# Weight-quantisation schedule: units regrouped over the first two step groups, prologue work reordered between ScalarE, VectorE and GpSimd

A Trainium2 kernel in raw Bass, reviewed for correctness before it was run.

## The reference

~~~python
import numpy as np
import jax
import jax.numpy as jnp
def _softmax(x, axis=-1):
    return jax.nn.softmax(x, axis=axis)
def _gelu(x):
    return jax.nn.gelu(x, approximate=True)
def _silu(x):
    return jax.nn.silu(x)
def _sigmoid(x):
    return jax.nn.sigmoid(x)
def _layernorm(x, axis=-1, eps=1e-05):
    m = jnp.mean(x, axis=axis, keepdims=True)
    v = jnp.var(x, axis=axis, keepdims=True)
    return (x - m) / jnp.sqrt(v + eps)
def _scatter_add(tgt, idx, src, axis=0):
    return tgt.at[idx].add(src)
def _segment_sum(src, seg, n):
    return jax.ops.segment_sum(src, seg, n)
kernel_name = 'mk_adaln_ffn_d1_seqx_r8_eb8bde'
def setup_inputs(seed: int=0):
    np.random.seed(seed)
    _w = jnp.asarray
    def _rec_inputs():
        import jax
        import jax.numpy as jnp
        _rk = jax.random.key(seed)
        x = -1.394e-06 + 0.9999 * jax.random.normal(jax.random.fold_in(_rk, 1), (128, 32, 256), jnp.float32)
        _lenS = 32 - jax.random.randint(jax.random.fold_in(_rk, 7), (128,), 0, max(1, 32 // 4) + 1, jnp.int32)
        _lenS2 = 32 - jax.random.randint(jax.random.fold_in(_rk, 8), (128,), 0, max(1, 32 // 4) + 1, jnp.int32)
        cond_2048 = -0.00499425 + 1.0058 * jax.random.normal(jax.random.fold_in(_rk, 11), (128, 256), jnp.float32)
        return (x, cond_2048)
    x, cond_2048 = _rec_inputs()
    def _L0_cond_setup():
        import jax, jax.numpy as jnp
        import numpy as np
        B, T, D = (16, 128, 256)
        key = jax.random.key(seed)
        k0, k1, k2, k3 = jax.random.split(key, 4)
        scale = 1.0 / np.sqrt(D)
        return {'initial_state': jax.random.normal(k0, (B, D), jnp.float32), 'inputs': jax.random.normal(k1, (B, T, D), jnp.float32), 'W_ih': jax.random.normal(k2, (D, 3 * D), jnp.float32) * scale, 'W_hh': jax.random.normal(k3, (D, 3 * D), jnp.float32) * scale, 'b_ih': jnp.zeros((3 * D,), jnp.float32), 'b_hh': jnp.zeros((3 * D,), jnp.float32)}
    _L0_cond_all = _L0_cond_setup()
    _L0_cond_in = {k: v for k, v in _L0_cond_all.items() if k in ('W_ih', 'W_hh', 'b_ih', 'b_hh')}
    del _L0_cond_all
    def _L0_ffn_setup():
        import jax, jax.numpy as jnp
        import numpy as np
        GROUP_SIZE = 64
        def ternary_quant(w_fp32, g=GROUP_SIZE):
            w = w_fp32.astype(jnp.bfloat16)
            w_g = w.reshape(-1, g)
            scale = jnp.clip(jnp.mean(jnp.abs(w_g), axis=-1, keepdims=True), 1e-08, None)
            q = jnp.clip(jnp.round(w_g / scale), -1, 1)
            w_hat = (q * scale).reshape(w.shape)
            return w + jax.lax.stop_gradient(w_hat - w)
        def rms_norm(x):
            eps = jnp.finfo(x.dtype).eps.astype(jnp.float32)
            xf = x.astype(jnp.float32)
            inv = jax.lax.rsqrt(jnp.mean(xf * xf, axis=-1, keepdims=True) + eps)
            return (xf * inv).astype(x.dtype)
        key = jax.random.key(seed)
        k1, k2, k3 = jax.random.split(key, 3)
        B, S, D = (2, 256, 256)
        H = 4 * D
        x = jax.random.normal(k1, (B, S, D), dtype=jnp.float32).astype(jnp.bfloat16)
        w_gate_up = jax.random.normal(k2, (2 * H, D), dtype=jnp.float32) * 0.02
        w_proj = jax.random.normal(k3, (D, H), dtype=jnp.float32) * 0.02
        return {'x': x, 'w_gate_up': w_gate_up, 'w_proj': w_proj}
    _L0_ffn_all = _L0_ffn_setup()
    _L0_ffn_in = {k: v for k, v in _L0_ffn_all.items() if k in ('w_gate_up', 'w_proj')}
    del _L0_ffn_all
    return {'x': x, 'cond_2048': cond_2048, 'L0_cond_W_ih': _L0_cond_in['W_ih'], 'L0_cond_W_hh': _L0_cond_in['W_hh'], 'L0_cond_b_ih': _L0_cond_in['b_ih'], 'L0_cond_b_hh': _L0_cond_in['b_hh'], 'L0_ffn_w_gate_up': _L0_ffn_in['w_gate_up'], 'L0_ffn_w_proj': _L0_ffn_in['w_proj']}
def reference(x, cond_2048, L0_cond_W_ih, L0_cond_W_hh, L0_cond_b_ih, L0_cond_b_hh, L0_ffn_w_gate_up, L0_ffn_w_proj):
    import jax
    import jax.numpy as jnp
    def _L0_cond_ref(initial_state, inputs, W_ih, W_hh, b_ih, b_hh):
        import jax, jax.numpy as jnp
        import numpy as np
        B, T, D = (16, 128, 256)
        def cell(h, x):
            gi = x @ W_ih + b_ih
            gh = h @ W_hh + b_hh
            i_r, i_z, i_n = jnp.split(gi, 3, axis=-1)
            h_r, h_z, h_n = jnp.split(gh, 3, axis=-1)
            r = jax.nn.sigmoid(i_r + h_r)
            z = jax.nn.sigmoid(i_z + h_z)
            n = jnp.tanh(i_n + r * h_n)
            h_new = (1.0 - z) * n + z * h
            return (h_new, h_new)
        xs = jnp.swapaxes(inputs, 0, 1)
        _, hs = jax.lax.scan(cell, initial_state, xs)
        return jnp.swapaxes(hs, 0, 1)
    def _L0_ffn_ref(x, w_gate_up, w_proj):
        import jax, jax.numpy as jnp
        import numpy as np
        GROUP_SIZE = 64
        def ternary_quant(w_fp32, g=GROUP_SIZE):
            w = w_fp32.astype(jnp.bfloat16)
            w_g = w.reshape(-1, g)
            scale = jnp.clip(jnp.mean(jnp.abs(w_g), axis=-1, keepdims=True), 1e-08, None)
            q = jnp.clip(jnp.round(w_g / scale), -1, 1)
            w_hat = (q * scale).reshape(w.shape)
            return w + jax.lax.stop_gradient(w_hat - w)
        def rms_norm(x):
            eps = jnp.finfo(x.dtype).eps.astype(jnp.float32)
            xf = x.astype(jnp.float32)
            inv = jax.lax.rsqrt(jnp.mean(xf * xf, axis=-1, keepdims=True) + eps)
            return (xf * inv).astype(x.dtype)
        wq_gu = ternary_quant(w_gate_up)
        gu = jnp.einsum('bsd,hd->bsh', x, wq_gu)
        gate, up = jnp.split(gu, 2, axis=-1)
        h = jax.nn.silu(gate) * up
        hn = rms_norm(h)
        wq_p = ternary_quant(w_proj)
        return jnp.einsum('bsh,dh->bsd', hn, wq_p)
    x = x + _L0_ffn_ref(_L0_cond_ref(cond_2048, x, L0_cond_W_ih, L0_cond_W_hh, L0_cond_b_ih, L0_cond_b_hh), L0_ffn_w_gate_up, L0_ffn_w_proj)
    return x
_drawn_inputs = setup_inputs
def setup_inputs(seed=0):
    import zlib
    import numpy as np
    out = dict(_drawn_inputs(seed))
    spreads = {'L0_cond_b_ih': (0.0, 0.1), 'L0_cond_b_hh': (0.0, 0.1)}
    factors = {}
    for name, (base, spread) in spreads.items():
        noise = np.random.default_rng([zlib.crc32(name.encode()), seed]).standard_normal(out[name].shape)
        drawn = base * np.exp(spread * noise) if base else spread * noise
        out[name] = jnp.asarray(drawn.astype(out[name].dtype))
    for name, factor in factors.items():
        out[name] = (out[name] * factor).astype(out[name].dtype)
    return out
~~~

## The kernel before

This version passed the check below.

~~~python
from contextlib import ExitStack
import concourse.bass as bass
from concourse import mybir
ALU = mybir.AluOpType
ACT = mybir.ActivationFunctionType
F32 = mybir.dt.float32
F32R = mybir.dt.float32r
BF16 = mybir.dt.bfloat16
P = 128
KD = 2
GS = 4
QG = 64
EPS = 2.0 ** -23
RING = 4
PE_BEFORE = [["C6", "G0", "in", "C7", "S"], ["G2", "U2", "in", "D0"],
             ["G4", "U4", "in", "D2"], ["G6", "U6", "in", "G7", "U7"]]
PE_AFTER = [["U0", "n", "G1", "U1"], ["n", "G3", "U3", "D1"], ["n", "G5", "U5", "D3"], ["n", "D4", "D5"]]
PE_ALONE = ["G0", "C6", "U0", "C7", "S", "G1", "U1", "G2", "U2", "D0", "G3", "U3", "D1", "G4", "U4", "D2",
            "G5", "U5", "D3", "G6", "U6", "D4", "G7", "U7", "D5", "D6", "D7", "T"]
def f32(ap):
    return ap.bitcast(F32)
def gru_ffn(nc, x, cond, w_ih, w_hh, b_ih, b_hh, w_gate_up, w_proj, out):
    B, T, D = x.shape
    H = w_proj.shape[1]
    HT = H // P
    NG = T // GS
    G3 = 3 * D
    BR = 64
    assert B == P and D == KD * P and HT == 8 and w_gate_up.shape[0] == 2 * H and GS == 4
    with ExitStack() as ctx:
        def sb(name, shape, dt=F32):
            return ctx.enter_context(nc.sbuf_tensor(name, shape, dt))
        def psum(name, shape):
            return ctx.enter_context(nc.psum_tensor(name, shape, F32))
        def sem(name):
            return ctx.enter_context(nc.semaphore(name))
        ps_rz = psum("ps_rz", [P, 512])
        ps_n = psum("ps_n", [P, 512])
        ps_gate = psum("ps_gate", [P, 2, 512])
        ps_up = psum("ps_up", [P, 512])
        ps_out = psum("ps_out", [P, GS, D])
        ps_tr = psum("ps_tr", [P, KD, 2, P])
        x_all = sb("x_all", [P, T, D])
        x_in = sb("x_in", [P, 2, D])
        xT_hi = sb("xT_hi", [P, 2, KD, P], F32R)
        xT_lo = sb("xT_lo", [P, 2, KD, P], F32R)
        wi = sb("wi", [P, KD, G3])
        wh = sb("wh", [P, KD, G3])
        wi_hi = sb("wi_hi", [P, KD, G3], F32R)
        wi_lo = sb("wi_lo", [P, KD, G3], F32R)
        wh_hi = sb("wh_hi", [P, KD, G3], F32R)
        wh_lo = sb("wh_lo", [P, KD, G3], F32R)
        b_raw = sb("b_raw", [P, 2, 2 * D])
        bias = sb("bias", [P, 1024], F32R)
        pick = sb("pick", [P, P], F32R)
        ident = sb("ident", [P, P])
        ones = sb("ones", [P, 1])
        table = sb("table", [P, 1])
        rz = sb("rz", [P, 2 * D])
        r_hn = sb("r_hn", [P, D])
        n_pre = sb("n_pre", [P, D])
        n_act = sb("n_act", [P, D])
        omz = sb("omz", [P, D])
        zh = sb("zh", [P, D])
        omz_n = sb("omz_n", [P, D])
        h_nat = sb("h_nat", [P, 2, D])
        new_hi = sb("new_hi", [P, KD, GS - 1, P], F32R)
        new_lo = sb("new_lo", [P, KD, GS - 1, P], F32R)
        grp_hi = sb("grp_hi", [P, KD, GS, P], F32R)
        grp_lo = sb("grp_lo", [P, KD, GS, P], F32R)
        wgu = sb("wgu", [P, 2 * HT, D])
        wpj = sb("wpj", [P, KD, H])
        wguT = sb("wguT", [P, KD, 2 * H], F32R)
        wpT = sb("wpT", [P, HT, D], F32R)
        q_abs = sb("q_abs", [P, 2, 512], BF16)
        q_sign = sb("q_sign", [P, 2, 512], BF16)
        q_mean = sb("q_mean", [P, 2, 512], BF16)
        q_scale = sb("q_scale", [P, 2, 512], BF16)
        q_keep = sb("q_keep", [P, 2, 512], BF16)
        q_sk = sb("q_sk", [P, 2, 512], BF16)
        q_ones = sb("q_ones", [P, P], BF16)
        sg = sb("sg", [P, 2, 512])
        gsg = sb("gsg", [P, 2, 512])
        hid = sb("hid", [P, 2, 512])
        hid_hi = sb("hid_hi", [P, RING, 512], F32R)
        hid_lo = sb("hid_lo", [P, RING, 512], F32R)
        hid_sq = sb("hid_sq", [P, 2, 512])
        sq_sum = sb("sq_sum", [P, 512])
        ms = sb("ms", [P, GS])
        inv = sb("inv", [P, GS])
        minus_half = sb("minus_half", [P, GS])
        o_st = sb("o_st", [P, GS, D])
        b_row = sg[:].rearrange("p a c -> p (a c)")
        b_hi = gsg[:].rearrange("p a c -> p (a c)").bitcast(F32R)
        q_diff, q_mag = (o_st[:, 2 * i:2 * i + 2, :].rearrange("p a c -> p (a c)").bitcast(BF16)
                         .rearrange("p (a c) -> p a c", a=2) for i in range(2))
        ld_x0, ld_xr, ld_c, ld_wi, ld_wh, ld_b = (sem(n) for n in
                                                  ("ld_x0", "ld_xr", "ld_c", "ld_wi", "ld_wh", "ld_b"))
        ld_w = [sem(f"ld_w{i}") for i in range(5)]
        zeroed, consts = sem("zeroed"), sem("consts")
        wi_hi_ok, wi_ok, wh_hi_ok, wh_ok = sem("wi_hi_ok"), sem("wi_ok"), sem("wh_hi_ok"), sem("wh_ok")
        b_sum_ok, b_hi_ok, bias_hi_ok, bias_lo_ok = (sem(n) for n in
                                                     ("b_sum_ok", "b_hi_ok", "bias_hi_ok", "bias_lo_ok"))
        q_tr, q_sum = sem("q_tr"), sem("q_sum")
        q_abs_ok, q_sign_ok, q_mean_ok = sem("q_abs_ok"), sem("q_sign_ok"), sem("q_mean_ok")
        q_scale_ok, q_keep_ok, q_sk_ok, q_w_ok = (sem(n) for n in
                                                  ("q_scale_ok", "q_keep_ok", "q_sk_ok", "q_w_ok"))
        q_diff_ok, q_mag_ok = sem("q_diff_ok"), sem("q_mag_ok")
        rz_sum, n_sum, hT, xT = sem("rz_sum"), sem("n_sum"), sem("hT"), sem("xT")
        x_in_ok, rz_ok, n_ok, h_hi, x_hi = (sem(n) for n in ("x_in_ok", "rz_ok", "n_ok", "h_hi", "x_hi"))
        r_hn_ok, n_pre_ok, zh_ok, omz_n_ok, h_ok, h_lo, x_lo = (
            sem(n) for n in ("r_hn_ok", "n_pre_ok", "zh_ok", "omz_n_ok", "h_ok", "h_lo", "x_lo"))
        grp_hi_ok, grp_lo_ok = sem("grp_hi_ok"), sem("grp_lo_ok")
        gate, up = sem("gate"), sem("up")
        sg_ok, hid_hi_ok, hid_sq_ok = sem("sg_ok"), sem("hid_hi_ok"), sem("hid_sq_ok")
        gsg_ok, hid_ok, hid_lo_ok = sem("gsg_ok"), sem("hid_ok"), sem("hid_lo_ok")
        sq_added = sem("sq_added")
        down, sq_tok, ms_ok, inv_ok, o_ok, stored = (
            sem(n) for n in ("down", "sq_tok", "ms_ok", "inv_ok", "o_ok", "stored"))
        def up_bank(G, j):
            return ps_rz if isinstance(G, int) and G == NG - 1 and j % 2 else ps_up
        def state(hi_lo, s):
            new, grp = (new_hi, grp_hi) if hi_lo == "hi" else (new_lo, grp_lo)
            return new[:, :, s, :] if s < GS - 1 else grp[:, :, s, :]
        units = [("gu", k, r) for r in (0, HT) for k in range(KD)]
        units += [("gu", k, r) for r in (4, HT + 4) for k in range(KD)]
        units += [("pj", 0, j) for j in range(0, HT, 2)]
        NU = len(units)
        unit_load = {0: 0, HT: 1, 4: 2, HT + 4: 3}
        prep_units = {0: [(2, 3), (4, 5), (6,), (7,)], 1: [(8, 9, 10), (11,), (), ()]}
        FIRST_LATE = 8
        def q_w_bank(u):
            return ps_gate[:, u % 2] if u < FIRST_LATE else ps_out[:, 0:2, :].rearrange("p a d -> p (a d)")
        def q_sum_bank(u):
            i = 2 * (u % 2) if u < FIRST_LATE else 2
            return ps_out[:, i:i + 2, :].rearrange("p a d -> p (a d)")
        def unit_dst(u):
            kind, k, r = units[u]
            if kind == "gu":
                return wguT[:, k, r * P:(r + 4) * P]
            return wpT[:, r:r + 2, :].rearrange("p j d -> p (j d)")
        block = ctx.enter_context(nc.Block())
        @block.sync
        def _(sp):
            gu = w_gate_up.rearrange("(r p) d -> p r d", p=P)
            def load_gate_up(i):
                r = (0, HT, 4, HT + 4)[i]
                sp.dma_start(wgu[:, r:r + 4, :], gu[:, r:r + 4, :]).then_inc(ld_w[i], 16)
            load_gate_up(0)
            sp.dma_start(h_nat[:, 1, :], cond).then_inc(ld_c, 16)
            for i, b in enumerate((b_ih, b_hh)):
                row = b.rearrange("(o n) -> o n", o=1).to_broadcast([BR, G3])
                sp.dma_start(b_raw[0:BR, i, :], row[:, 0:2 * D]).then_inc(ld_b, 16)
                sp.dma_start(b_row[0:BR, (2 + i) * D:(3 + i) * D], row[:, 2 * D:G3]).then_inc(ld_b, 16)
            sp.dma_start(wi[:], w_ih.rearrange("(k p) n -> p k n", p=P)).then_inc(ld_wi, 16)
            sp.dma_start(x_all[:, 0:GS, :], x[:, 0:GS, :]).then_inc(ld_x0, 16)
            sp.dma_start(wh[:], w_hh.rearrange("(k p) n -> p k n", p=P)).then_inc(ld_wh, 16)
            for i in range(1, 4):
                load_gate_up(i)
            sp.dma_start(wpj[:], w_proj.rearrange("(k p) h -> p k h", p=P)).then_inc(ld_w[4], 16)
            sp.dma_start(x_all[:, GS:T, :], x[:, GS:T, :]).then_inc(ld_xr, 16)
            def store(G):
                sp.wait_ge(o_ok, G + 1)
                sp.dma_start(out[:, bass.ts(G, GS), :], o_st[:]).then_inc(stored, 16)
            with sp.Fori(0, NG) as G:
                store(G)
            sp.wait_ge(stored, 16 * NG)
        @block.gpsimd
        def _(pool):
            nc.gpsimd.memset(ident[:], 0.0).then_inc(zeroed, 1)
            nc.gpsimd.memset(f32(pick[:]), 0.0).then_inc(zeroed, 1)
            nc.gpsimd.memset(f32(bias[:]), 0.0).then_inc(zeroed, 1)
            nc.gpsimd.memset(q_ones[:], 0.0).then_inc(zeroed, 1)
            pool.wait_ge(zeroed, 4)
            nc.gpsimd.affine_select(out=ident[:], in_=ident[:], compare_op=ALU.not_equal, fill=1.0,
                                    base=0, pattern=[[-1, P]], channel_multiplier=1).then_inc(consts, 1)
            nc.gpsimd.memset(ones[:], 1.0).then_inc(consts, 1)
            nc.gpsimd.memset(minus_half[:], -0.5).then_inc(consts, 1)
            parts = [f32(pick[row:row + 1, :]) for row in (0, 32)]
            parts += [q_ones[h * QG:(h + 1) * QG, h * QG:(h + 1) * QG] for h in range(P // QG)]
            for n, part in enumerate(parts):
                pool.wait_ge(consts, 3 + n)
                nc.gpsimd.memset(part, 1.0).then_inc(consts, 1)
            pool.wait_ge(ld_b, 64)
            pool.wait_ge(consts, 7)
            nc.gpsimd.tensor_tensor(b_row[0:BR, 0:512], b_raw[0:BR, 0, :], b_raw[0:BR, 1, :],
                                    ALU.add).then_inc(b_sum_ok, 1)
            pool.wait_ge(b_sum_ok, 1)
            pool.wait_ge(wh_hi_ok, 2)
            nc.gpsimd.tensor_tensor(wh_lo[:, 1], wh[:, 1], f32(wh_hi[:, 1]), ALU.subtract).then_inc(wh_ok, 1)
            def straight_through(u):
                b = u % 2
                pool.wait_ge(q_scale_ok, u + 1)
                if u >= 2:
                    pool.wait_ge(q_w_ok, u - 1)
                nc.gpsimd.tensor_tensor(q_diff[:, b], q_scale[:, b], q_abs[:, b],
                                        ALU.subtract).then_inc(q_diff_ok, 1)
                pool.wait_ge(q_diff_ok, u + 1)
                nc.gpsimd.tensor_tensor(q_mag[:, b], q_abs[:, b], q_diff[:, b],
                                        ALU.add).then_inc(q_mag_ok, 1)
            for u in range(FIRST_LATE):
                straight_through(u)
            def tile(G, j):
                n = 8 * G + j
                pool.wait_ge(hid_hi_ok, n + 1)
                nc.gpsimd.tensor_tensor(hid_lo[:, j % RING], hid[:, j % 2], f32(hid_hi[:, j % RING]),
                                        ALU.subtract).then_inc(hid_lo_ok, 1)
                if j:
                    pool.wait_ge(hid_sq_ok, n + 1)
                    if j > 1:
                        pool.wait_ge(sq_added, 7 * G + j - 1)
                    nc.gpsimd.tensor_tensor(sq_sum[:], sq_sum[:], hid_sq[:, j % 2],
                                            ALU.add).then_inc(sq_added, 1)
            def finish(G):
                pool.wait_ge(ms_ok, G + 1)
                nc.gpsimd.tensor_tensor(inv[:], ms[:], minus_half[:], ALU.pow).then_inc(inv_ok, 1)
            def iteration(g, carry):
                if carry:
                    tile(g - 2, 7)
                    finish(g - 2)
                for j in range(HT - 1):
                    if isinstance(g, int) and g == 1 and j == 0:
                        for u in prep_units[1][0]:
                            straight_through(u)
                    tile(g - 1, j)
                    if isinstance(g, int) and g == 1 and j == 0:
                        for u in prep_units[1][1]:
                            straight_through(u)
            iteration(1, False)
            with pool.Fori(2, NG) as g:
                iteration(g, True)
            iteration(NG, True)
            finish(NG - 1)
        @block.scalar
        def _(act):
            def rz_gates(t):
                act.wait_ge(rz_sum, t + 1)
                nc.scalar.activation(rz[:], ps_rz[:], ACT.Sigmoid).then_inc(rz_ok, 1)
            def n_gate(t):
                act.wait_ge(n_pre_ok, t + 1)
                nc.scalar.activation(n_act[:], n_pre[:], ACT.Tanh).then_inc(n_ok, 1)
            def state_hi(t, s):
                act.wait_ge(hT, t + 2)
                nc.scalar.copy(state("hi", s), ps_tr[:, :, 0, :]).then_inc(h_hi, 1)
            def input_hi(t, b):
                act.wait_ge(xT, t + 1)
                nc.scalar.copy(xT_hi[:, b], ps_tr[:, :, 1, :]).then_inc(x_hi, 1)
            def stage(t, b):
                nc.scalar.copy(x_in[:, b, :], x_all[:, t, :]).then_inc(x_in_ok, 1)
            def silu_part(G, j):
                act.wait_ge(gate, 8 * G + j + 1)
                nc.scalar.activation(sg[:, j % 2], ps_gate[:, j % 2], ACT.Sigmoid).then_inc(sg_ok, 1)
            def hidden_parts(G, j):
                act.wait_ge(hid_ok, 8 * G + j + 1)
                nc.scalar.copy(hid_hi[:, j % RING], hid[:, j % 2]).then_inc(hid_hi_ok, 1)
                if j == 0:
                    if not (isinstance(G, int) and G == 0):
                        act.wait_ge(sq_tok, G)
                    nc.scalar.activation(sq_sum[:], hid[:, 0], ACT.Square).then_inc(hid_sq_ok, 1)
                    return
                if j >= 3:
                    act.wait_ge(sq_added, 7 * G + j - 2)
                elif not (isinstance(G, int) and G == 0):
                    act.wait_ge(sq_added, 7 * G)
                nc.scalar.activation(hid_sq[:, j % 2], hid[:, j % 2], ACT.Square).then_inc(hid_sq_ok, 1)
            def q_abs_of(u):
                b = u % 2
                act.wait_ge(q_tr, u + 1)
                if u >= 2:
                    act.wait_ge(q_mag_ok, u - 1)
                    act.wait_ge(q_keep_ok, u - 1)
                nc.scalar.activation(q_abs[:, b], q_w_bank(u), ACT.Abs).then_inc(q_abs_ok, 1)
            def q_signs(u):
                b = u % 2
                if u >= 2:
                    act.wait_ge(q_sk_ok, u - 1)
                nc.scalar.activation(q_sign[:, b], q_w_bank(u), ACT.Sign).then_inc(q_sign_ok, 1)
            def q_means(u):
                b = u % 2
                act.wait_ge(q_sum, u + 1)
                if u >= 2:
                    act.wait_ge(q_scale_ok, u - 1)
                nc.scalar.activation(q_mean[:, b], q_sum_bank(u), ACT.Copy,
                                     scale=1.0 / QG).then_inc(q_mean_ok, 1)
            act.wait_ge(consts, 2)
            nc.scalar.activation(table[:], ones[:], ACT.Sigmoid)
            act.wait_ge(hT, 1)
            nc.scalar.copy(state("hi", GS - 1), ps_tr[:, :, 0, :]).then_inc(h_hi, 1)
            q_abs_of(0)
            q_abs_of(1)
            for k in range(KD):
                if k == 0:
                    act.wait_ge(ld_wi, 16)
                nc.scalar.copy(wi_hi[:, k], wi[:, k]).then_inc(wi_hi_ok, 1)
            act.wait_ge(b_sum_ok, 1)
            nc.scalar.copy(bias[0:32, :], b_row[0:32, :]).then_inc(bias_hi_ok, 1)
            input_hi(0, 0)
            q_signs(0)
            q_signs(1)
            q_means(0)
            q_means(1)
            for k in range(KD):
                if k == 0:
                    act.wait_ge(ld_wh, 16)
                nc.scalar.copy(wh_hi[:, k], wh[:, k]).then_inc(wh_hi_ok, 1)
            input_hi(1, 1)
            stage(2, 0)
            def iteration(g, ffn, carry):
                for s in range(GS):
                    t = GS * g + s
                    last = isinstance(g, int) and g == NG - 1
                    units_now = prep_units[g][s] if isinstance(g, int) and g in prep_units else ()
                    if ffn and s:
                        hidden_parts(g - 1, 2 * s - 1)
                    elif carry:
                        hidden_parts(g - 2, 7)
                    rz_gates(t)
                    if not (last and s >= 2):
                        input_hi(t + 2, s % 2)
                    n_gate(t)
                    if not ffn:
                        for u in units_now:
                            q_abs_of(u)
                    elif units_now:
                        q_abs_of(units_now[0])
                        q_signs(units_now[0])
                    if ffn:
                        silu_part(g - 1, 2 * s)
                        if s == 3:
                            silu_part(g - 1, 7)
                    if ffn and units_now:
                        q_means(units_now[0])
                    state_hi(t, s)
                    if s == 3:
                        nc.scalar.copy(grp_hi[:, :, 0:3, :], f32(new_hi[:])).then_inc(grp_hi_ok, 1)
                    if not ffn:
                        for u in units_now:
                            q_signs(u)
                        for u in units_now:
                            q_means(u)
                    for u in units_now[1:] if ffn else ():
                        q_abs_of(u)
                        q_signs(u)
                        if u == units_now[1]:
                            hidden_parts(g - 1, 2 * s)
                        q_means(u)
                    if ffn:
                        if len(units_now) < 2:
                            hidden_parts(g - 1, 2 * s)
                        if s < 3:
                            silu_part(g - 1, 2 * s + 1)
                    if not (last and s >= 1):
                        if isinstance(g, int) and g == 0 and s == 1:
                            act.wait_ge(ld_xr, 16)
                        stage(t + 3, (s + 1) % 2)
            iteration(0, False, False)
            iteration(1, True, False)
            with act.Fori(2, NG - 1) as g:
                iteration(g, True, True)
            iteration(NG - 1, True, True)
            hidden_parts(NG - 2, 7)
            for j in range(HT):
                silu_part(NG - 1, j)
                if j:
                    hidden_parts(NG - 1, j - 1)
            hidden_parts(NG - 1, HT - 1)
        @block.vector
        def _(dve):
            def candidate(t, s):
                dve.wait_ge(rz_ok, t + 1)
                nc.vector.tensor_scalar(omz[:], rz[:, D:2 * D], -1.0, 1.0, ALU.mult, ALU.add)
                nc.vector.tensor_tensor(zh[:], rz[:, D:2 * D], h_nat[:, (s + 1) % 2, :],
                                        ALU.mult).then_inc(zh_ok, 1)
                dve.wait_ge(n_sum, t + 1)
                nc.vector.tensor_tensor(r_hn[:], rz[:, 0:D], ps_n[:, D:2 * D], ALU.mult).then_inc(r_hn_ok, 1)
                dve.wait_ge(r_hn_ok, t + 1)
                nc.vector.tensor_tensor(n_pre[:], r_hn[:], ps_n[:, 0:D], ALU.add).then_inc(n_pre_ok, 1)
            def new_state(t, s):
                dve.wait_ge(n_ok, t + 1)
                dve.wait_ge(zh_ok, t + 1)
                nc.vector.tensor_tensor(omz_n[:], omz[:], n_act[:], ALU.mult).then_inc(omz_n_ok, 1)
                dve.wait_ge(omz_n_ok, t + 1)
                nc.vector.tensor_tensor(h_nat[:, s % 2, :], omz_n[:], zh[:], ALU.add).then_inc(h_ok, 1)
            def state_lo(t, s):
                dve.wait_ge(h_hi, t + 2)
                nc.vector.tensor_tensor(state("lo", s), ps_tr[:, :, 0, :], f32(state("hi", s)),
                                        ALU.subtract).then_inc(h_lo, 1)
            def input_lo(t, b):
                dve.wait_ge(x_hi, t + 1)
                nc.vector.tensor_tensor(xT_lo[:, b], ps_tr[:, :, 1, :], f32(xT_hi[:, b]),
                                        ALU.subtract).then_inc(x_lo, 1)
            def gated(G, j):
                dve.wait_ge(sg_ok, 8 * G + j + 1)
                nc.vector.tensor_tensor(gsg[:, j % 2], sg[:, j % 2], ps_gate[:, j % 2],
                                        ALU.mult).then_inc(gsg_ok, 1)
            def hidden(G, j):
                n = 8 * G + j
                dve.wait_ge(gsg_ok, n + 1)
                dve.wait_ge(up, n + 1)
                if not (isinstance(G, int) and n < 2):
                    dve.wait_ge(hid_sq_ok, n - 1)
                    dve.wait_ge(hid_lo_ok, n - 1)
                nc.vector.tensor_tensor(hid[:, j % 2], gsg[:, j % 2], up_bank(G, j)[:],
                                        ALU.mult).then_inc(hid_ok, 1)
            def mean_square(G):
                dve.wait_ge(sq_tok, G + 1)
                nc.vector.tensor_scalar(ms[:], ps_gate[:, 1, 0:GS], 1.0 / H, EPS, ALU.mult,
                                        ALU.add).then_inc(ms_ok, 1)
            def rows_out(G):
                dve.wait_ge(down, G + 1)
                dve.wait_ge(inv_ok, G + 1)
                if not (isinstance(G, int) and G == 0):
                    dve.wait_ge(stored, 16 * G)
                for s in range(GS):
                    last = nc.vector.scalar_tensor_tensor(
                        out=o_st[:, s, :], in0=ps_out[:, s, :], scalar=inv[:, s:s + 1],
                        in1=x_all[:, GS * G + s, :], op0=ALU.mult, op1=ALU.add)
                last.then_inc(o_ok, 1)
            def quantise(u):
                b = u % 2
                dve.wait_ge(q_mean_ok, u + 1)
                if u >= 2:
                    dve.wait_ge(q_diff_ok, u - 1)
                nc.vector.tensor_scalar(q_scale[:, b], q_mean[:, b], 1e-8, None, ALU.max).then_inc(q_scale_ok, 1)
                dve.wait_ge(q_scale_ok, u + 1)
                nc.vector.scalar_tensor_tensor(out=q_keep[:, b], in0=q_scale[:, b], scalar=257.0 / 512.0,
                                               in1=q_abs[:, b], op0=ALU.mult, op1=ALU.is_lt).then_inc(q_keep_ok, 1)
                dve.wait_ge(q_keep_ok, u + 1)
                dve.wait_ge(q_sign_ok, u + 1)
                nc.vector.tensor_tensor(q_sk[:, b], q_keep[:, b], q_sign[:, b], ALU.mult).then_inc(q_sk_ok, 1)
            def signed(u):
                b = u % 2
                dve.wait_ge(q_mag_ok, u + 1)
                dve.wait_ge(q_sk_ok, u + 1)
                nc.vector.tensor_tensor(unit_dst(u), q_mag[:, b], q_sk[:, b], ALU.mult).then_inc(q_w_ok, 1)
            dve.wait_ge(h_hi, 1)
            nc.vector.tensor_tensor(state("lo", GS - 1), ps_tr[:, :, 0, :], f32(state("hi", GS - 1)),
                                    ALU.subtract).then_inc(h_lo, 1)
            dve.wait_ge(b_sum_ok, 1)
            nc.vector.tensor_copy(b_hi[32:BR, :], b_row[32:BR, :]).then_inc(b_hi_ok, 1)
            dve.wait_ge(b_hi_ok, 1)
            nc.vector.tensor_tensor(bias[32:BR, :], b_row[32:BR, :], f32(b_hi[32:BR, :]),
                                    ALU.subtract).then_inc(bias_lo_ok, 1)
            for k in range(KD):
                dve.wait_ge(wi_hi_ok, k + 1)
                nc.vector.tensor_tensor(wi_lo[:, k], wi[:, k], f32(wi_hi[:, k]), ALU.subtract).then_inc(wi_ok, 1)
            input_lo(0, 0)
            quantise(0)
            quantise(1)
            dve.wait_ge(wh_hi_ok, 1)
            nc.vector.tensor_tensor(wh_lo[:, 0], wh[:, 0], f32(wh_hi[:, 0]), ALU.subtract).then_inc(wh_ok, 1)
            input_lo(1, 1)
            def iteration(g, ffn, carry):
                late = [0, 1] if isinstance(g, int) and g == 0 else []
                for s in range(GS):
                    t = GS * g + s
                    last = isinstance(g, int) and g == NG - 1
                    units_now = prep_units[g][s] if isinstance(g, int) and g in prep_units else ()
                    if ffn and s:
                        gated(g - 1, 2 * s - 1)
                        hidden(g - 1, 2 * s - 1)
                    candidate(t, s)
                    if not (last and s >= 2):
                        input_lo(t + 2, s % 2)
                    new_state(t, s)
                    for u in late:
                        signed(u)
                    late = []
                    if ffn:
                        gated(g - 1, 2 * s)
                        if s:
                            hidden(g - 1, 2 * s)
                        if s == 3:
                            gated(g - 1, 7)
                            hidden(g - 1, 7)
                    if carry and s == 0:
                        mean_square(g - 2)
                    if ffn and units_now:
                        quantise(units_now[0])
                    state_lo(t, s)
                    if s == 3:
                        nc.vector.tensor_copy(grp_lo[:, :, 0:3, :], f32(new_lo[:])).then_inc(grp_lo_ok, 1)
                    if ffn and s == 0:
                        if units_now:
                            signed(units_now[0])
                        hidden(g - 1, 0)
                        for u in units_now[1:]:
                            quantise(u)
                            signed(u)
                    elif ffn:
                        late = units_now
                    else:
                        for u in units_now:
                            quantise(u)
                        late = units_now
                    if carry and s == 0:
                        rows_out(g - 2)
                for u in late:
                    signed(u)
            iteration(0, False, False)
            dve.wait_ge(ld_xr, 16)
            iteration(1, True, False)
            with dve.Fori(2, NG - 1) as g:
                iteration(g, True, True)
            iteration(NG - 1, True, True)
            for j in range(HT):
                gated(NG - 1, j)
                hidden(NG - 1, j)
                if j == 0:
                    mean_square(NG - 2)
                if j == 1:
                    rows_out(NG - 2)
            dve.wait_ge(hid_hi_ok, HT * NG)
            dve.wait_ge(hid_lo_ok, HT * NG - 1)
            nc.vector.tensor_tensor(hid_lo[:, (HT - 1) % RING], hid[:, (HT - 1) % 2],
                                    f32(hid_hi[:, (HT - 1) % RING]), ALU.subtract).then_inc(hid_lo_ok, 1)
            dve.wait_ge(hid_sq_ok, HT * NG)
            dve.wait_ge(sq_added, (HT - 1) * NG - 1)
            nc.vector.tensor_tensor(sq_sum[:], sq_sum[:], hid_sq[:, (HT - 1) % 2], ALU.add).then_inc(sq_added, 1)
            mean_square(NG - 1)
            rows_out(NG - 1)
        @block.tensor
        def _(pe):
            def add_bias(bank, c):
                pe.matmul(bank[:], pick[:], bias[:, c:c + 512], start=True, stop=False)
            def three_passes(dst, hi, lo, w_hi, w_lo, cols, stop):
                for k in range(KD):
                    pe.matmul(dst, hi[:, k, :], w_hi[:, k, cols], start=False, stop=False)
                    pe.matmul(dst, hi[:, k, :], w_lo[:, k, cols], start=False, stop=False)
                for k in range(KD):
                    mm = pe.matmul(dst, lo[:, k, :], w_hi[:, k, cols], start=False, stop=stop and k == KD - 1)
                return mm
            def input_rz(t, b):
                if not (isinstance(t, int) and t == 0):
                    pe.wait_ge(rz_ok, t)
                pe.wait_ge(x_lo, t + 1)
                add_bias(ps_rz, 0)
                three_passes(ps_rz[:], xT_hi[:, b], xT_lo[:, b], wi_hi, wi_lo, slice(0, 512), False)
            def input_n(t, b):
                if not (isinstance(t, int) and t == 0):
                    pe.wait_ge(n_pre_ok, t)
                add_bias(ps_n, 512)
                three_passes(ps_n[:, 0:D], xT_hi[:, b], xT_lo[:, b], wi_hi, wi_lo, slice(512, G3), False)
            def state_product(t, s):
                hi, lo = state("hi", (s - 1) % GS), state("lo", (s - 1) % GS)
                pe.wait_ge(h_hi, t + 1)
                cols = slice(0, 512)
                for k in range(KD):
                    pe.matmul(ps_rz[:], hi[:, k, :], wh_hi[:, k, cols], start=False, stop=False)
                    pe.matmul(ps_rz[:], hi[:, k, :], wh_lo[:, k, cols], start=False, stop=False)
                pe.wait_ge(h_lo, t + 1)
                for k in range(KD):
                    mm = pe.matmul(ps_rz[:], lo[:, k, :], wh_hi[:, k, cols], start=False, stop=(k == KD - 1))
                mm.then_inc(rz_sum, 1)
                three_passes(ps_n[:, D:2 * D], hi, lo, wh_hi, wh_lo, slice(512, G3), True).then_inc(n_sum, 1)
            def transpose_input(t, b, src):
                for k in range(KD):
                    mm = pe.transpose(ps_tr[:, k, 1, :], src[:, k * P:(k + 1) * P], ident[:])
                mm.then_inc(xT, 1)
            def transpose_state(t, s):
                pe.wait_ge(h_ok, t + 1)
                if not (isinstance(t, int) and t >= T - 2):
                    pe.wait_ge(x_lo, t + 3)
                for k in range(KD):
                    mm = pe.transpose(ps_tr[:, k, 0, :], h_nat[:, s % 2, k * P:(k + 1) * P], ident[:])
                mm.then_inc(hT, 1)
            def hidden_product(bank, G, j, row_tile, signal):
                for k in range(KD):
                    w = wguT[:, k, row_tile * P:(row_tile + 1) * P]
                    for i, part in enumerate((grp_hi, grp_lo)):
                        mm = pe.matmul(bank, w, part[:, k].rearrange("p s b -> p (s b)"),
                                       start=(k == 0 and i == 0), stop=(k == KD - 1 and i == 1))
                mm.then_inc(signal, 1)
            def gate_product(G, j):
                n = 8 * G + j
                if isinstance(G, int) and G == 0 and j in (0, 4):
                    pe.wait_ge(q_w_ok, FIRST_LATE // 2 if j == 0 else FIRST_LATE)
                    pe.wait_ge(q_sign_ok, FIRST_LATE)
                if j == 0:
                    pe.wait_ge(grp_hi_ok, G + 1)
                    pe.wait_ge(grp_lo_ok, G + 1)
                if j == 1 and not (isinstance(G, int) and G == 0):
                    pe.wait_ge(ms_ok, G)
                if not (isinstance(G, int) and n < 2):
                    pe.wait_ge(gsg_ok, n - 1)
                hidden_product(ps_gate[:, j % 2], G, j, j, gate)
            def up_product(G, j):
                n = 8 * G + j
                alone = isinstance(G, int) and G == NG - 1
                if alone and j:
                    pe.wait_ge(hid_ok, n - 1)
                elif not (isinstance(G, int) and n < 1):
                    pe.wait_ge(hid_ok, n)
                hidden_product(up_bank(G, j)[:], G, j, HT + j, up)
            def down_product(G, j):
                if isinstance(G, int) and G == 0:
                    pe.wait_ge(q_w_ok, FIRST_LATE + j // 2 + 1)
                    pe.wait_ge(q_mean_ok, NU)
                elif j == 0:
                    pe.wait_ge(o_ok, G)
                for part, ok in ((hid_hi, hid_hi_ok), (hid_lo, hid_lo_ok)):
                    pe.wait_ge(ok, 8 * G + j + 1)
                    for s in range(GS):
                        mm = pe.matmul(ps_out[:, s, :], part[:, j % RING, s * P:(s + 1) * P], wpT[:, j, :],
                                       start=(j == 0 and s % 2 == 0 and part is hid_hi),
                                       stop=(j == HT - 1 and part is hid_lo), skip_group_check=True)
                if j == HT - 1:
                    mm.then_inc(down, 1)
            def token_squares(G):
                pe.wait_ge(sq_added, 7 * (G + 1))
                pe.wait_ge(gsg_ok, 8 * (G + 1))
                for s in range(GS):
                    mm = pe.matmul(ps_gate[:, 1, s:s + 1], sq_sum[:, s * P:(s + 1) * P], ones[:],
                                   start=True, stop=True)
                mm.then_inc(sq_tok, 1)
            def q_transpose(u):
                kind, k, r = units[u]
                pe.wait_ge(ld_w[unit_load[r] if kind == "gu" else 4], 16)
                if u == FIRST_LATE:
                    pe.wait_ge(q_mean_ok, u - 1)
                elif u >= 2:
                    pe.wait_ge(q_sign_ok, u if u > FIRST_LATE else u - 1)
                for i in range(4):
                    src = wgu[:, r + i, k * P:(k + 1) * P] if kind == "gu" else \
                        wpj[:, i % 2, (r + i // 2) * P:(r + i // 2 + 1) * P]
                    mm = pe.transpose(q_w_bank(u)[:, i * P:(i + 1) * P], src, ident[:])
                mm.then_inc(q_tr, 1)
            def q_group_sums(u):
                b = u % 2
                pe.wait_ge(q_abs_ok, u + 1)
                if u >= 2:
                    pe.wait_ge(q_mean_ok, u if u >= FIRST_LATE else u - 1)
                pe.matmul(q_sum_bank(u), q_ones[:], q_abs[:, b],
                          start=True, stop=True).then_inc(q_sum, 1)
            def ffn_item(g, item):
                kind, j = item[0], int(item[1:] or 0)
                if kind == "G":
                    gate_product(g - 1, j)
                elif kind == "U":
                    up_product(g - 1, j)
                elif kind == "D":
                    down_product(g - 1, j)
                elif kind == "C":
                    down_product(g - 2, j)
                else:
                    token_squares(g - 2 if kind == "S" else g - 1)
            def iteration(g, ffn, carry):
                for s in range(GS):
                    t = GS * g + s
                    last = isinstance(g, int) and g == NG - 1
                    units_now = list(prep_units[g][s]) if isinstance(g, int) and g in prep_units else []
                    summed = list(units_now)
                    state_product(t, s)
                    if not (last and s >= 2):
                        pe.wait_ge(x_in_ok, t + 1)
                        transpose_input(t + 2, s % 2, x_in[:, s % 2, :])
                    for _ in range(min(len(units_now), 1 if ffn else 2)):
                        q_transpose(units_now.pop(0))
                    for item in PE_BEFORE[s]:
                        if item == "in":
                            if not (last and s == 3):
                                input_rz(t + 1, (s + 1) % 2)
                            if ffn and summed:
                                q_group_sums(summed.pop(0))
                                if units_now:
                                    q_transpose(units_now.pop(0))
                        elif ffn and (carry or item[0] not in "CS"):
                            ffn_item(g, item)
                    transpose_state(t, s)
                    if not ffn:
                        for u in summed:
                            q_group_sums(u)
                    for item in PE_AFTER[s]:
                        if item == "n":
                            if not (last and s == 3):
                                input_n(t + 1, (s + 1) % 2)
                        elif ffn:
                            ffn_item(g, item)
                        if ffn and summed:
                            q_group_sums(summed.pop(0))
                            if units_now:
                                q_transpose(units_now.pop(0))
            pe.wait_ge(consts, 7)
            pe.wait_ge(ld_c, 16)
            for k in range(KD):
                mm = pe.transpose(ps_tr[:, k, 0, :], h_nat[:, 1, k * P:(k + 1) * P], ident[:])
            mm.then_inc(hT, 1)
            q_transpose(0)
            q_transpose(1)
            pe.wait_ge(h_lo, 1)
            pe.wait_ge(ld_x0, 16)
            transpose_input(0, 0, x_all[:, 0, :])
            q_group_sums(0)
            q_group_sums(1)
            pe.wait_ge(x_lo, 1)
            transpose_input(1, 1, x_all[:, 1, :])
            pe.wait_ge(bias_hi_ok, 1)
            pe.wait_ge(bias_lo_ok, 1)
            pe.wait_ge(wi_ok, KD)
            input_rz(0, 0)
            input_n(0, 0)
            pe.wait_ge(wh_ok, KD)
            pe.wait_ge(x_lo, 2)
            iteration(0, False, False)
            iteration(1, True, False)
            with pe.Fori(2, NG - 1) as g:
                iteration(g, True, True)
            iteration(NG - 1, True, True)
            pe.wait_ge(rz_ok, T)
            for item in PE_ALONE:
                ffn_item(NG, item)
_INS = ['x', 'cond_2048', 'L0_cond_W_ih', 'L0_cond_W_hh', 'L0_cond_b_ih', 'L0_cond_b_hh',
        'L0_ffn_w_gate_up', 'L0_ffn_w_proj']
_OUTS = [((128, 32, 256), 'float32')]
def kernel(**inputs):
    import numpy as _np
    import concourse.bacc as _bacc
    from concourse import mybir as _mybir
    from concourse.bass_utils import run_bass_kernel_spmd as _run
    nc = _bacc.Bacc("TRN2", target_bir_lowering=False, num_devices=1)
    arrays, args = {}, []
    for name in _INS:
        a = _np.ascontiguousarray(inputs[name])
        arrays[f"in_{name}_dram"] = a
        args.append(nc.dram_tensor(f"in_{name}_dram", a.shape, _mybir.dt.from_np(a.dtype), kind="ExternalInput").ap())
    for i, (shape, dtype) in enumerate(_OUTS):
        dt = _mybir.dt.from_np(_np.dtype(dtype))
        args.append(nc.dram_tensor(f"out_{i}_dram", shape, dt, kind="ExternalOutput").ap())
    gru_ffn(nc, *args)
    r = _run(nc, [arrays], core_ids=[0])
    got = tuple(r.results[0][f"out_{i}_dram"] for i in range(len(_OUTS)))
    return got[0]
~~~

## The change

The change finishes ternary weight preparation earlier and more evenly. Units 2 to 9 now run in pairs over the four steps of group 0, leaving only units 10 and 11 for group 1. VectorE quantises a pair stage by stage, so each stage's wait is hidden behind the other unit's work. The last `signed` pair of group 0 is deferred into group 1. The prologue computes the bias earlier and puts both halves of `wh_lo` on VectorE, which frees GpSimd for the straight-through arithmetic.

~~~diff
--- before.py
+++ after.py
@@ -126,10 +126,10 @@
         units += [("gu", k, r) for r in (4, HT + 4) for k in range(KD)]
         units += [("pj", 0, j) for j in range(0, HT, 2)]
         NU = len(units)
         unit_load = {0: 0, HT: 1, 4: 2, HT + 4: 3}
-        prep_units = {0: [(2, 3), (4, 5), (6,), (7,)], 1: [(8, 9, 10), (11,), (), ()]}
-        FIRST_LATE = 8
+        prep_units = {0: [(2, 3), (4, 5), (6, 7), (8, 9)], 1: [(10, 11), (), (), ()]}
+        FIRST_LATE = 10
         def q_w_bank(u):
             return ps_gate[:, u % 2] if u < FIRST_LATE else ps_out[:, 0:2, :].rearrange("p a d -> p (a d)")
         def q_sum_bank(u):
             i = 2 * (u % 2) if u < FIRST_LATE else 2
@@ -184,11 +184,8 @@
             pool.wait_ge(ld_b, 64)
             pool.wait_ge(consts, 7)
             nc.gpsimd.tensor_tensor(b_row[0:BR, 0:512], b_raw[0:BR, 0, :], b_raw[0:BR, 1, :],
                                     ALU.add).then_inc(b_sum_ok, 1)
-            pool.wait_ge(b_sum_ok, 1)
-            pool.wait_ge(wh_hi_ok, 2)
-            nc.gpsimd.tensor_tensor(wh_lo[:, 1], wh[:, 1], f32(wh_hi[:, 1]), ALU.subtract).then_inc(wh_ok, 1)
             def straight_through(u):
                 b = u % 2
                 pool.wait_ge(q_scale_ok, u + 1)
                 if u >= 2:
@@ -219,14 +216,12 @@
                     tile(g - 2, 7)
                     finish(g - 2)
                 for j in range(HT - 1):
                     if isinstance(g, int) and g == 1 and j == 0:
-                        for u in prep_units[1][0]:
-                            straight_through(u)
+                        straight_through(FIRST_LATE)
                     tile(g - 1, j)
                     if isinstance(g, int) and g == 1 and j == 0:
-                        for u in prep_units[1][1]:
-                            straight_through(u)
+                        straight_through(FIRST_LATE + 1)
             iteration(1, False)
             with pool.Fori(2, NG) as g:
                 iteration(g, True)
             iteration(NG, True)
@@ -287,24 +282,24 @@
             act.wait_ge(hT, 1)
             nc.scalar.copy(state("hi", GS - 1), ps_tr[:, :, 0, :]).then_inc(h_hi, 1)
             q_abs_of(0)
             q_abs_of(1)
+            act.wait_ge(b_sum_ok, 1)
+            nc.scalar.copy(bias[0:32, :], b_row[0:32, :]).then_inc(bias_hi_ok, 1)
             for k in range(KD):
                 if k == 0:
                     act.wait_ge(ld_wi, 16)
                 nc.scalar.copy(wi_hi[:, k], wi[:, k]).then_inc(wi_hi_ok, 1)
-            act.wait_ge(b_sum_ok, 1)
-            nc.scalar.copy(bias[0:32, :], b_row[0:32, :]).then_inc(bias_hi_ok, 1)
             input_hi(0, 0)
             q_signs(0)
+            q_means(0)
             q_signs(1)
-            q_means(0)
             q_means(1)
+            input_hi(1, 1)
             for k in range(KD):
                 if k == 0:
                     act.wait_ge(ld_wh, 16)
                 nc.scalar.copy(wh_hi[:, k], wh[:, k]).then_inc(wh_hi_ok, 1)
-            input_hi(1, 1)
             stage(2, 0)
             def iteration(g, ffn, carry):
                 for s in range(GS):
                     t = GS * g + s
@@ -320,8 +315,10 @@
                     n_gate(t)
                     if not ffn:
                         for u in units_now:
                             q_abs_of(u)
+                        for u in units_now:
+                            q_signs(u)
                     elif units_now:
                         q_abs_of(units_now[0])
                         q_signs(units_now[0])
                     if ffn:
@@ -333,10 +330,8 @@
                     state_hi(t, s)
                     if s == 3:
                         nc.scalar.copy(grp_hi[:, :, 0:3, :], f32(new_hi[:])).then_inc(grp_hi_ok, 1)
                     if not ffn:
-                        for u in units_now:
-                            q_signs(u)
                         for u in units_now:
                             q_means(u)
                     for u in units_now[1:] if ffn else ():
                         q_abs_of(u)
@@ -415,20 +410,25 @@
                     last = nc.vector.scalar_tensor_tensor(
                         out=o_st[:, s, :], in0=ps_out[:, s, :], scalar=inv[:, s:s + 1],
                         in1=x_all[:, GS * G + s, :], op0=ALU.mult, op1=ALU.add)
                 last.then_inc(o_ok, 1)
-            def quantise(u):
-                b = u % 2
-                dve.wait_ge(q_mean_ok, u + 1)
-                if u >= 2:
-                    dve.wait_ge(q_diff_ok, u - 1)
-                nc.vector.tensor_scalar(q_scale[:, b], q_mean[:, b], 1e-8, None, ALU.max).then_inc(q_scale_ok, 1)
-                dve.wait_ge(q_scale_ok, u + 1)
-                nc.vector.scalar_tensor_tensor(out=q_keep[:, b], in0=q_scale[:, b], scalar=257.0 / 512.0,
-                                               in1=q_abs[:, b], op0=ALU.mult, op1=ALU.is_lt).then_inc(q_keep_ok, 1)
-                dve.wait_ge(q_keep_ok, u + 1)
-                dve.wait_ge(q_sign_ok, u + 1)
-                nc.vector.tensor_tensor(q_sk[:, b], q_keep[:, b], q_sign[:, b], ALU.mult).then_inc(q_sk_ok, 1)
+            def quantise(*us):
+                for u in us:
+                    dve.wait_ge(q_mean_ok, u + 1)
+                    if u >= 2:
+                        dve.wait_ge(q_diff_ok, u - 1)
+                    nc.vector.tensor_scalar(q_scale[:, u % 2], q_mean[:, u % 2], 1e-8, None,
+                                            ALU.max).then_inc(q_scale_ok, 1)
+                for u in us:
+                    dve.wait_ge(q_scale_ok, u + 1)
+                    nc.vector.scalar_tensor_tensor(out=q_keep[:, u % 2], in0=q_scale[:, u % 2],
+                                                   scalar=257.0 / 512.0, in1=q_abs[:, u % 2], op0=ALU.mult,
+                                                   op1=ALU.is_lt).then_inc(q_keep_ok, 1)
+                for u in us:
+                    dve.wait_ge(q_keep_ok, u + 1)
+                    dve.wait_ge(q_sign_ok, u + 1)
+                    nc.vector.tensor_tensor(q_sk[:, u % 2], q_keep[:, u % 2], q_sign[:, u % 2],
+                                            ALU.mult).then_inc(q_sk_ok, 1)
             def signed(u):
                 b = u % 2
                 dve.wait_ge(q_mag_ok, u + 1)
                 dve.wait_ge(q_sk_ok, u + 1)
@@ -445,14 +445,17 @@
                 dve.wait_ge(wi_hi_ok, k + 1)
                 nc.vector.tensor_tensor(wi_lo[:, k], wi[:, k], f32(wi_hi[:, k]), ALU.subtract).then_inc(wi_ok, 1)
             input_lo(0, 0)
             quantise(0)
+            input_lo(1, 1)
+            for k in range(KD):
+                dve.wait_ge(wh_hi_ok, k + 1)
+                nc.vector.tensor_tensor(wh_lo[:, k], wh[:, k], f32(wh_hi[:, k]), ALU.subtract).then_inc(wh_ok, 1)
             quantise(1)
-            dve.wait_ge(wh_hi_ok, 1)
-            nc.vector.tensor_tensor(wh_lo[:, 0], wh[:, 0], f32(wh_hi[:, 0]), ALU.subtract).then_inc(wh_ok, 1)
-            input_lo(1, 1)
             def iteration(g, ffn, carry):
                 late = [0, 1] if isinstance(g, int) and g == 0 else []
+                if isinstance(g, int) and g == 1:
+                    late = list(prep_units[0][-1])
                 for s in range(GS):
                     t = GS * g + s
                     last = isinstance(g, int) and g == NG - 1
                     units_now = prep_units[g][s] if isinstance(g, int) and g in prep_units else ()
@@ -480,24 +483,18 @@
                     state_lo(t, s)
                     if s == 3:
                         nc.vector.tensor_copy(grp_lo[:, :, 0:3, :], f32(new_lo[:])).then_inc(grp_lo_ok, 1)
                     if ffn and s == 0:
-                        if units_now:
-                            signed(units_now[0])
                         hidden(g - 1, 0)
                         for u in units_now[1:]:
+                            signed(u - 1)
                             quantise(u)
-                            signed(u)
-                    elif ffn:
-                        late = units_now
+                            late = [u]
                     else:
-                        for u in units_now:
-                            quantise(u)
+                        quantise(*units_now)
                         late = units_now
                     if carry and s == 0:
                         rows_out(g - 2)
-                for u in late:
-                    signed(u)
             iteration(0, False, False)
             dve.wait_ge(ld_xr, 16)
             iteration(1, True, False)
             with dve.Fori(2, NG - 1) as g:
@@ -573,9 +570,9 @@
                 mm.then_inc(signal, 1)
             def gate_product(G, j):
                 n = 8 * G + j
                 if isinstance(G, int) and G == 0 and j in (0, 4):
-                    pe.wait_ge(q_w_ok, FIRST_LATE // 2 if j == 0 else FIRST_LATE)
+                    pe.wait_ge(q_w_ok, j + 4)
                     pe.wait_ge(q_sign_ok, FIRST_LATE)
                 if j == 0:
                     pe.wait_ge(grp_hi_ok, G + 1)
                     pe.wait_ge(grp_lo_ok, G + 1)
@@ -593,9 +590,9 @@
                     pe.wait_ge(hid_ok, n)
                 hidden_product(up_bank(G, j)[:], G, j, HT + j, up)
             def down_product(G, j):
                 if isinstance(G, int) and G == 0:
-                    pe.wait_ge(q_w_ok, FIRST_LATE + j // 2 + 1)
+                    pe.wait_ge(q_w_ok, HT + j // 2 + 1)
                     pe.wait_ge(q_mean_ok, NU)
                 elif j == 0:
                     pe.wait_ge(o_ok, G)
                 for part, ok in ((hid_hi, hid_hi_ok), (hid_lo, hid_lo_ok)):
~~~

## The check

The check is the build for the chip, then a run in the instruction-level simulator with its race detector on. The run must end, and the outputs must be finite and agree with the reference within bounds. The ways it can end:

A. it passes
B. a data race: two accesses to the same memory (SBUF, PSUM or DRAM) that nothing orders, a PSUM bank conflict among them
C. a semaphore race: a wait that different increments can meet, or an increment or clear that is not ordered with a wait and can change what the wait sees
D. deadlock or hang: instructions wait on each other for ever, whether the build finds the cycle, the simulator stops, or the run times out
E. NaN or inf turns up in an output or on the way
F. wrong values: finite, but they differ from the reference by more than the check allows
G. a read of memory that was never written or still holds another tile's data, or an access out of bounds
H. the build refuses the kernel: no space, an operand or instruction that the hardware rules do not allow, or a check of the builder such as low-precision accumulation
I. the chip stops the program with an error

## The review, before the run

Unit numbering: 0–1 are gate rows 0–3, 2–3 up rows 8–11, 4–5 gate rows 4–7, 6–7 up rows 12–15, and 8–11 are `w_proj`. With `FIRST_LATE = 10`, units 8 and 9 are transposed into `ps_gate`, and only 10 and 11 into `ps_out`.

**PSUM handover, the riskiest area.**
- Unit 8 enters `ps_gate[:, 0]` after `q_sign_ok` 7, and unit 9 enters `ps_gate[:, 1]` after 8. ScalarE does `Abs` before `Sign`, so both reads of the old unit are over.
- The first gate product waits for `pe.wait_ge(q_sign_ok, FIRST_LATE)`, now 10, which covers units 8 and 9 in both banks.
- Unit 10 transposes into `ps_out` bank 0 after `q_mean_ok` 9, which is the read of unit 8's sums there. Its own sums go to bank 1 after `q_mean_ok` 10, the read of unit 9's sums.
- Unit 11 transposes after `q_sign_ok` 11, and its sums wait for `q_mean_ok` 11.
- `down_product` of group 0 waits for `q_mean_ok` 12. ScalarE issues `q_signs(11)` before `q_means(11)`, so both `ps_out` banks are free.

**Finished weights.**
- `pe.wait_ge(q_w_ok, j + 4)` gives 4 at G0 (units 0–3) and 8 at G4 (units 4–7). That covers exactly the gate and up tiles used.
- `HT + j // 2 + 1` gives 9, 10 and 11 for D0, D2 and D4, matching units 8, 9 and 10.
- C6 and C7 of group 0 run with a register `G` and have no `q_w_ok` wait. `signed(11)` runs on VectorE in group 1, step 1, well before the `h_lo` increment that `state_product(8)` awaits. The weights are therefore ordered, and earlier than before.

**Deferred `signed`.** The end-of-iteration loop is gone. `late = list(prep_units[0][-1])` carries 8 and 9 into group 1. There `signed(10)` precedes `quantise(11)`, and `late = [u]` leaves 11 for step 1. Every unit is signed exactly once, in order, so `q_w_ok` reaches 12.

**Ping-pong scratch.**
- `q_abs` is rewritten after `q_mag_ok` and `q_keep_ok` at u−1. The PE read is covered through the `q_sum`, `q_mean` and `q_scale` chain.
- `q_sign` waits for `q_sk_ok` u−1, `q_mean` for `q_scale_ok` u−1, and `q_scale` for `q_diff_ok` u−1.
- `q_mag` waits for `q_w_ok` u−1.
- A pair always uses two different slots, so batching in `quantise(*us)` does not overwrite its partner. `q_keep` and `q_sk` reuse stays on VectorE, which waits for its own `q_scale_ok` u+1 before writing `q_keep` and for its own `q_keep_ok` u+1 before writing `q_sk`.
- `q_diff` and `q_mag` alias `o_st`. `rows_out(0)` comes in group 2, after `signed(11)`.

**Deadlock, prologue.** The wait before ScalarE's early bias copy needs only GpSimd and `ld_b`. `q_means(0)` needs `q_sum` 1, which needs `q_abs_ok` 1 and, ahead of it in PE's queue, `h_lo` 1 and `ld_x0`. `input_hi(1, 1)` needs `xT` 2, which needs `x_lo` 1, and VectorE issues that before `quantise(0)`. `wh_ok` gets two VectorE increments, and PE waits for `KD` = 2.

**Deadlock, group 0.** In each step `q_signs` of a pair needs the previous pair's `q_sk`. VectorE finishes that pair at the end of the preceding step.

**Deadlock, group 1.**
- `q_abs_of(11)` needs `q_mag_ok` 10, from `straight_through(9)`, which needs `q_w_ok` 8. That is reached in group 0.
- GpSimd runs unit 10, then `tile(0, 0)`, then unit 11.
- The tile needs `hidden_parts(0, 0)`, which follows `q_signs(11)` and needs `q_sk_ok` 10, already reached.
- `signed(10)` needs `q_mag_ok` 11, which does not depend on the tile.
- `quantise(11)` needs `q_sum` 12, which PE issues right after U0. No cycle remains.

**Removed waits.** GpSimd no longer waits for `wh_hi_ok`. Its later operands are ordered by `q_scale_ok`. `b_row` readers still wait for `b_sum_ok`, and ScalarE reuses `sg` only after later VectorE semaphores.

**Shapes and numerics.** Operand shapes, thresholds, dtypes and arithmetic are unchanged. Moving `wh_lo[:, 1]` to VectorE uses the same subtraction already used for half 0.

The least-trusted place is the `ps_gate` to `ps_out` switch at unit 10, and its counts close.

A 92%, B 3%, C 1%, D 2%, E 0.5%, F 0.5%, G 0.5%, H 0.5%, I 0%.
Forecast: A

## The result

The version passed the check.

## Which parts matter

Each of these was run through the same check:

- the change without its part at lines 449 to 494 (from `quantise(1)`) of the kernel before: deadlocked ("DeadlockException: Deadlock detected! / simulate(): machine quiescent with 13 timeline(s) still parked — deadlock: /   core 0 I-116: parked on SemWait { wait: SyncWait { sync_type: semaphore, id: 126, ant_name: Some("q_scale_ok"), wait_mode: sem_ge_imm, wait_value: Some(3), wait_reg: None }, receive_overhead_ns: 8 }")
- the change without its part at lines 498 to 597 (from `for u in late:`) of the kernel before: passed the check

## Why

**`wh_lo` and `wh_ok`.** The tensor engine waits `pe.wait_ge(wh_ok, KD)`, which is 2, just before `iteration(0, False, False)`. The new prologue removes GpSimd's `wh_lo[:, 1]` and lets VectorE issue both halves in `for k in range(KD):`, each after `dve.wait_ge(wh_hi_ok, k + 1)`. That makes two increments.

The run without the part from `quantise(1)` shows what a slip costs. With that part reverted, VectorE does only half 0, while GpSimd's half stays deleted, so `wh_ok` stops at 1. By the code, the tensor engine then parks before `iteration(0, False, False)`, so `q_transpose(2)` inside it is never reached. ScalarE waits for `rz_sum` 1 and VectorE for `rz_ok` 1, ahead of `quantise(2)`. GpSimd has finished `straight_through(0)` and `straight_through(1)` and waits in `straight_through(2)` for `q_scale_ok` 3. The tool prints that last wait. By the code it lies at the far end of this chain, and the missing increment is its start.

That part also contains `late = list(prep_units[0][-1])`. Without it, and with the trailing loop gone, units 8 and 9 would never be signed. The run stops before that could show.

**Deferred `signed` and `q_w_ok`.** In the full change each unit is signed once and in order: 8 and 9 in group 1 step 0, 10 just before `quantise(11)`, 11 in step 1. The total is 12. The waits follow unit numbers. `pe.wait_ge(q_w_ok, j + 4)` asks for 4 and 8. `HT + j // 2 + 1` asks for 9, 10 and 11 for the tiles of units 8, 9 and 10.

The run without the part from `for u in late:` passed, but it does not show those lines to be idle. Three pieces were reverted together. The kept loop signs 8 and 9 at the end of group 0, and the carried `late` signs them again in group 1. `q_w_ok` then climbs to 14, with 9 and 10 for the first signings, 11 and 12 for the repeats, 13 for unit 10 and 14 for unit 11. The old waits become 5, 10 and then 11, 12 and 13, and each still covers the unit it needs. The repeats write the same values. They read `q_mag` before GpSimd may refill slot 0 for unit 10, because `pool.wait_ge(q_scale_ok, u + 1)` needs `quantise(10)`, which VectorE issues later. The old waits without the old loop would ask for 13 out of 12 at D4 and hang. That is not run.

**PSUM handover.** The first gate product waits for `q_sign_ok` 10, so ScalarE has finished reading units 8 and 9 in `ps_gate`. Unit 10 enters `ps_out` after `q_mean_ok` 9, and its sums wait for 10. `down_product` of group 0 waits for `q_mean_ok` 12, which ScalarE raises after `q_signs(11)`. Leaving `FIRST_LATE` at 8 would place units 8 and 9 both in the first `ps_out` bank while they run as a pair. That is not run.

**Group 1 order.** `hidden(g - 1, 0)` now precedes `signed(10)`. GpSimd runs unit 10, then `tile(0, 0)`, then unit 11. The tile needs `hid` from that `hidden` call and ScalarE's copy after `q_signs(11)`, whose wait of `q_sk_ok` 10 is met in group 0. No cycle forms.

The evidence does not isolate batched `quantise(*us)`, the ScalarE reordering or the handover. The pass covers them only together.

## On a chip

The pass shows no chip run. The Trainium skill's PSUM page says that two engines on one bank and quadrant at once raise an error on hardware, so the `ps_gate` and `ps_out` handovers rest on the semaphore lines in the code. Whether the regrouping gains time is shown by nothing above.

## The review in hindsight

The forecast was right. The counting decided it: "`wh_ok` gets two VectorE increments, and PE waits for `KD` = 2" is the point at which the first reverted part hangs, and "Every unit is signed exactly once, in order, so `q_w_ok` reaches 12" settles the deferred signing against the new waits.

The review ranked the switch from `ps_gate` to `ps_out` at unit 10 as least trusted. No run with a part left out touches it alone, so that ranking is neither confirmed nor refuted. The `wh_ok` line is one short sentence, yet much rests on it, because its producer moved between engines: the deletion on GpSimd without the addition on VectorE leaves `wh_ok` at 1.

The review checked the new thresholds against the new signing order, which is what the forecast needed. How the trailing `signed` loop and the old thresholds offset each other is a matter of the second reverted run, not of the version that was forecast.

## What to carry to other kernels

When a producer moves from one engine to another, recount every increment of its semaphore against the fixed waits, because a deletion without its counterpart leaves the consumer short. In a deadlock report, walk back from the printed wait in code order: the wait named may be the last in the chain, far from the missing increment. A reverted part that still passes does not prove its lines idle, since several pieces in it may offset each other, as two extra increments did here against higher thresholds.
